# A change to a kernel

A Trainium2 kernel in Tile for eight cores. Each change is traced through the code before it is run; then its result is given, and at the end why.

## The inputs

From the reference program:

~~~python
kernel_name = 'mk_xattn_seq_d2_seqx_r4_fa158f'
~~~

The reference program's inputs, by name, type and shape, before any split over the cores:

~~~text
x: bfloat16 [64, 256, 256]
ctx_1024: bfloat16 [64, 77, 256]
L0_xattn_wq: bfloat16 [256, 1024]
L0_xattn_wk: bfloat16 [256, 1024]
L0_xattn_wv: bfloat16 [256, 1024]
L0_xattn_wo: bfloat16 [1024, 256]
L0_xattn_norm_w: bfloat16 [256]
L1_xattn_mq_w: bfloat16 [16, 256, 16]
L1_xattn_mq_b: bfloat16 [16, 16]
L1_xattn_mk_w: bfloat16 [16, 256, 16]
L1_xattn_mk_b: bfloat16 [16, 16]
L1_xattn_mv_w: bfloat16 [16, 256, 16]
L1_xattn_mv_b: bfloat16 [16, 16]
L1_xattn_m_proj_w: bfloat16 [256, 256]
L1_xattn_m_proj_b: bfloat16 [256]
L1_xattn_cq_w: bfloat16 [16, 256, 16]
L1_xattn_cq_b: bfloat16 [16, 16]
L1_xattn_ck_w: bfloat16 [16, 256, 16]
L1_xattn_ck_b: bfloat16 [16, 16]
L1_xattn_cv_w: bfloat16 [16, 256, 16]
L1_xattn_cv_b: bfloat16 [16, 16]
L1_xattn_c_proj_w: bfloat16 [256, 256]
L1_xattn_c_proj_b: bfloat16 [256]
L1_xattn_f_w1: bfloat16 [256, 1024]
L1_xattn_f_b1: bfloat16 [1024]
L1_xattn_f_w2: bfloat16 [1024, 256]
L1_xattn_f_b2: bfloat16 [256]
L1_xattn_ln1_g: bfloat16 [256]
L1_xattn_ln1_b: bfloat16 [256]
L1_xattn_ln2_g: bfloat16 [256]
L1_xattn_ln2_b: bfloat16 [256]
L1_xattn_ln3_g: bfloat16 [256]
L1_xattn_ln3_b: bfloat16 [256]
~~~

## The kernel

This version passes the check below.

~~~python
from contextlib import ExitStack
from concourse import mybir
import concourse.bass as bass
BF = mybir.dt.bfloat16
F32 = mybir.dt.float32
A = mybir.AluOpType
AF = mybir.ActivationFunctionType
AX = mybir.AxisListType
NEG = -1.0e30
NB = 8
SHIFT = 64.0
SAFE = 1.0e30
REST = (4, 7, 11, 20, 28, 40)
ORDER = (
    "0000101111022000012200210101100021100011001110311110222231220331400221344402223001422110223312031125"
    "0342550551002410441401000225311332513024214303411413502330332144423144044105513600246360122031204711"
    "2331505222153516000403120111123451234425536774535445567275275223665624332643257747343233542222645366"
    "2345674355674473746767776546667377467374533463576347634544663455333345673456677545544446777645665766"
    "5765767666577576557657775656757655556756676667767666676777777777"
)
def input_shard_spec():
    c = ("core_a", "core_b", "hbm")
    return {"x": (c, None, None), "ctx_1024": (c, None, None)}
def kernel(tc, ins, outs):
    nc = tc.nc
    out = outs[0]
    x_in, ctx_in = ins["x"], ins["ctx_1024"]
    L0 = lambda n: ins["L0_xattn_" + n]
    L1 = lambda n: ins["L1_xattn_" + n]
    with ExitStack() as outer:
        cp = outer.enter_context(tc.sbuf_pool(name="const", bufs=1))
        inner = ExitStack()
        psc = inner.enter_context(tc.psum_pool(name="sc", bufs=2))
        pmm = inner.enter_context(tc.psum_pool(name="mm", bufs=4))
        wp = inner.enter_context(tc.sbuf_pool(name="work", bufs=2))
        def mm_tile(dtype=F32):
            return pmm.tile([128, 512 if dtype == F32 else 1024], dtype, name="mm", tag="mm")
        def evac(eng, dst, src, bias=None, scale=None, relu=False):
            if eng == "v":
                if scale is not None and bias is not None:
                    nc.vector.tensor_scalar(dst, src, scale, bias, op0=A.mult, op1=A.add)
                elif scale is not None:
                    nc.vector.tensor_scalar(dst, src, scale, None, op0=A.mult)
                elif bias is not None and relu:
                    nc.vector.tensor_scalar(dst, src, bias, 0.0, op0=A.add, op1=A.max)
                elif bias is not None:
                    nc.vector.tensor_scalar(dst, src, bias, None, op0=A.add)
                else:
                    nc.vector.tensor_copy(dst, src)
            else:
                kw = {}
                if scale is not None:
                    kw["scale"] = scale
                if bias is not None:
                    kw["bias"] = bias
                func = AF.Relu if relu else (AF.Identity if kw else AF.Copy)
                nc.scalar.activation(dst, src, func, **kw)
        K = {}
        wp_p = [3]
        aw = {}
        voff = {}
        SC = lambda: psc.tile([128, 2, 512], F32, name="sc", tag="sc")
        def load_w(eng, ap, kt, n, name):
            t = cp.tile([128, kt, n], BF, name=name)
            eng.dma_start(out=t[:], in_=ap.rearrange("(p k) n -> p k n" if kt == 2 else "(k p) n -> p k n", p=128))
            return t
        def load_hw(eng, ap, name):
            t = cp.tile([128, 16, 2, 16], BF, name=name) if name[-1] == "v" else wp.tile([128, 16, 2, 16], BF, name=name, tag="qu", bufs=7)
            eng.dma_start(out=t[:].rearrange("p h k d -> p h (k d)"), in_=ap.rearrange("h (p k) d -> p h (k d)", k=2))
            return t
        def load_pw(eng, ap, name):
            t = cp.tile([128, 2, 256], BF, name=name)
            eng.dma_start(out=t[:], in_=ap.rearrange("(k p) n -> p k n", p=128))
            return t
        def vgroup(pre, i):
            fl = lambda k: (f"{pre}{k}b", L1(f"{pre}{k}_b").rearrange("h d -> (h d)"), 2)
            return [(f"g{i}", L1(f"ln{i}_g"), 2), (f"b{i}", L1(f"ln{i}_b"), 2), fl("q"), fl("k"), fl("v")]
        vecs = [("nw", L0("norm_w"), 2)] + vgroup("m", 1) + vgroup("c", 2)
        vecs += [("g3", L1("ln3_g"), 2), ("b3", L1("ln3_b"), 2), ("fb1", L1("f_b1"), 8)]
        nvec = sum(n for _, _, n in vecs)
        vec_bf = cp.tile([128, nvec], BF, name="vec_bf")
        vec = cp.tile([128, nvec], F32, name="vec")
        off = 0
        for name, ap, n in vecs:
            voff[name] = off
            off += n
        V = lambda name, k: vec[:, voff[name] + k : voff[name] + k + 1]
        def load_vec(eng, i):
            name, ap, n = vecs[i]
            pat = "(p k) -> p k" if name[0] in "gn" or name in ("b1", "b2", "b3") else "(k p) -> p k"
            eng.dma_start(out=vec_bf[:, voff[name] : voff[name] + n], in_=ap.rearrange(pat, p=128))
        x_tiles = {}
        def load_x(b):
            t = wp.tile([128, 2, 256], BF, name="xbf", tag="xbf", bufs=4)
            nc.sync.dma_start(out=t[:], in_=x_in[b].rearrange("(j q) d -> q j d", q=128))
            x_tiles[b] = t
        ident = cp.tile([128, 128], BF, name="ident")
        nc.gpsimd.memset(ident[:], 1.0)
        nc.gpsimd.affine_select(out=ident[:], in_=ident[:], pattern=[[-1, 128]], compare_op=A.is_equal, fill=0.0, base=0, channel_multiplier=1)
        mhalf = cp.tile([128, 4], F32, name="mhalf")
        nc.vector.memset(mhalf[:], -0.5)
        load_x(0)
        load_x(1)
        load_x(2)
        ctx_n = cp.tile([77, 8, 256], BF, name="ctx_n")
        nc.scalar.dma_start(out=ctx_n[:], in_=ctx_in.rearrange("b k d -> k b d"))
        wk = load_w(nc.sync, L0("wk"), 2, 1024, "wk")
        load_vec(nc.scalar, 0)
        wq = load_w(nc.sync, L0("wq"), 2, 1024, "wq")
        wv = load_w(nc.scalar, L0("wv"), 2, 1024, "wv")
        K["wo"] = load_w(nc.sync, L0("wo"), 8, 256, "wo")
        rowb = cp.tile([1, 3, 256], BF, name="rowb")
        for i, pre in enumerate("mc"):
            for k in range(5):
                load_vec(nc.sync, 1 + 5 * i + k)
            for k in "qkv":
                aw[pre + k] = load_hw(nc.sync, L1(pre + k + "_w"), "w_" + pre + k)
            aw[pre + "p"] = load_pw(nc.sync, L1(pre + "_proj_w"), "w_" + pre + "p")
            nc.sync.dma_start(out=rowb[:, i, :], in_=L1(pre + "_proj_b").rearrange("(o n) -> o n", o=1))
        for k in range(11, 14):
            load_vec(nc.sync, k)
        K["f1"] = load_w(nc.sync, L1("f_w1"), 2, 1024, "f1")
        K["f2"] = load_w(nc.sync, L1("f_w2"), 8, 256, "f2")
        nc.sync.dma_start(out=rowb[:, 2, :], in_=L1("f_b2").rearrange("(o n) -> o n", o=1))
        va0 = []
        for i in range(3):
            t = cp.tile([77, 16, 65], BF, name=f"va0{i}")
            nc.vector.memset(t[:, :, 64:65], 1.0)
            va0.append(t)
        ctxT = cp.tile([128, 2, 616], BF, name="ctxT")
        def setup_ctx():
            for k in range(2):
                ps = mm_tile(BF)
                for b in range(8):
                    nc.tensor.transpose(ps[:, b * 128 : b * 128 + 77], ctx_n[:, b, k::2], ident[:77, :77])
                (nc.scalar.copy if k else nc.vector.tensor_copy)(ctxT[:, k, :].rearrange("p (b c) -> p b c", c=77), ps[:].rearrange("p (b c) -> p b c", c=128)[:, :, 0:77])
        def setup_rest():
            for nm, n in (("m", 256), ("c", 77)):
                K["qs_" + nm] = [cp.tile([128, 4, 256], BF, name=f"qs_{nm}{i}") for i in range(3)]
                K["ks_" + nm] = [cp.tile([128, 4, n], BF, name=f"ks_{nm}{i}") for i in range(3)]
            K["va_m"] = [cp.tile([128, 2, 16, 17], BF, name=f"vam{i}") for i in range(3)]
            K["va_c"] = [cp.tile([77, 16, 17], BF, name=f"vac{i}") for i in range(3)]
            for i in range(3):
                nc.vector.memset(K["qs_m"][i][:], 0.0)
                nc.gpsimd.memset(K["ks_m"][i][:], 1.0)
            yield
            ones_row = cp.tile([1, 128], BF, name="ones_row")
            nc.gpsimd.memset(ones_row[:], 1.0)
            K["brow"] = brow = cp.tile([128, 3, 256], F32, name="brow")
            mkS = cp.tile([128, 4, 128], BF, name="mkS")
            mkN = cp.tile([16, 128], BF, name="mkN")
            i32r = cp.tile([128, 32], BF, name="i32r")
            i16r = cp.tile([16, 16, 16], BF, name="i16r")
            bmask = cp.tile([128, 8, 16], BF, name="bmask")
            K["mkS"], K["mkN"], K["i32r"], K["i16r"], K["bmask"] = mkS, mkN, i32r, i16r, bmask
            nc.vector.memset(mkS[:], 0.0)
            nc.vector.memset(mkN[:], 0.0)
            for t in (i32r, i16r, bmask):
                nc.vector.memset(t[:], 1.0)
            nc.gpsimd.affine_select(out=mkN[:], in_=mkN[:], pattern=[[1, 128]], compare_op=A.is_ge, fill=NEG, base=0, channel_multiplier=-1)
            nc.gpsimd.affine_select(out=i16r[:], in_=i16r[:], pattern=[[0, 16], [-1, 16]], compare_op=A.is_equal, fill=0.0, base=0, channel_multiplier=1)
            nc.gpsimd.affine_select(out=bmask[:], in_=bmask[:], pattern=[[-16, 8], [0, 16]], compare_op=A.is_ge, fill=0.0, base=0, channel_multiplier=1)
            nc.gpsimd.affine_select(out=bmask[:], in_=bmask[:], pattern=[[16, 8], [0, 16]], compare_op=A.is_ge, fill=0.0, base=15, channel_multiplier=-1)
            for h in range(4):
                sl = slice(32 * h, 32 * h + 32)
                nc.gpsimd.affine_select(out=mkS[sl], in_=mkS[sl], pattern=[[32, 4], [-1, 128]], compare_op=A.is_ge, fill=NEG, base=0, channel_multiplier=1)
                nc.gpsimd.affine_select(out=i32r[sl], in_=i32r[sl], pattern=[[-1, 32]], compare_op=A.is_equal, fill=0.0, base=0, channel_multiplier=1)
            yield
            for i in range(3):
                nc.vector.memset(K["va_m"][i][:, :, :, 16:17], 1.0)
                nc.vector.memset(K["va_c"][i][:, :, 16:17], 1.0)
                nc.vector.memset(K["qs_c"][i][:], 0.0)
                nc.gpsimd.memset(K["ks_c"][i][:], 1.0)
            yield
            nc.vector.tensor_copy(vec[:, 2:12], vec_bf[:, 2:12])
            bvb = cp.tile([128, 4, 128], BF, name="bvb")
            def pack(pre):
                for k in "qk":
                    w = cp.tile([128, 2, 256], BF, name="pk_" + pre + k)
                    nc.gpsimd.tensor_copy(w[:].rearrange("p k (h d) -> p h k d", d=16), aw[pre + k][:])
                    aw[pre + k] = w
            def row(i):
                if i < 2:
                    for k in range(2):
                        nc.vector.tensor_copy(bvb[:, 2 * i + k, :], V("mc"[i] + "vb", k).to_broadcast([128, 128]))
                ps = mm_tile()
                nc.tensor.matmul(ps[:, 0:256], lhsT=ones_row[:], rhs=rowb[:, i, :], start=True, stop=(i == 2))
                if i < 2:
                    for k in range(2):
                        nc.tensor.matmul(ps[:, 0:256], lhsT=bvb[:, 2 * i + k, :], rhs=aw["mc"[i] + "p"][:, k, :], start=False, stop=(k == 1))
                nc.vector.tensor_copy(brow[:, i, :], ps[:, 0:256])
            pack("m")
            yield
            row(0)
            yield
            pack("c")
            nc.vector.tensor_copy(vec[:, 12:], vec_bf[:, 12:])
            row(1)
            row(2)
            yield
        def transpose_in(xh, gname, bname):
            xT = wp.tile([128, 2, 256], BF, name="xT", tag="xT", bufs=4)
            ps = mm_tile(BF)
            for k in range(2):
                for tt in range(2):
                    nc.tensor.transpose(ps[:, k * 256 + tt * 128 : k * 256 + tt * 128 + 128], xh[:, tt, k::2], ident[:])
            for k in range(2):
                evac("a" if k else "v", xT[:, k, :], ps[:, k * 256 : k * 256 + 256], scale=V(gname, k), bias=None if bname is None else V(bname, k))
            return xT
        def stats(x):
            st = wp.tile([128, 2, 6], F32, name="st", tag="st", bufs=4)
            mv = wp.tile([128, 2, 2], F32, name="mv", tag="mv", bufs=4)
            for tt in range(2):
                nc.vector.bn_stats(st[:, tt, :], x[:, tt, :])
                nc.vector.bn_aggr(mv[:, tt, :], st[:, tt, :])
            return mv
        def rstd_of(v, eps):
            r = wp.tile([128, 2], F32, name="rstd", tag="rstd", bufs=4)
            t = wp.tile([128, 2], F32, name="rstd_a", tag="rstd_a", bufs=4)
            nc.vector.tensor_scalar(t[:], v, eps, None, op0=A.add)
            nc.gpsimd.tensor_tensor(r[:], t[:], mhalf[:, 0:2], op=A.pow)
            return r
        def layer_norm_h(x):
            mv = stats(x)
            r = rstd_of(mv[:, :, 1], 1e-5)
            xh = wp.tile([128, 2, 256], BF, name="xh", tag="xh", bufs=4)
            for tt in range(2):
                nc.vector.tensor_scalar(xh[:, tt, :], x[:, tt, :], mv[:, tt, 0:1], r[:, tt : tt + 1], op0=A.subtract, op1=A.mult)
            return xh
        def spread(src, dsts, n):
            for dst in dsts:
                for t in range(2):
                    nc.sync.dma_start(
                        out=dst[0::2].rearrange("p (m t) c -> p m t c", m=2)[:, :, t, :],
                        in_=src[64 * t : 64 * t + 64, :, :n],
                    )
        def sampled_c(qu, ku, qs, causal):
            kbd = wp.tile([128, 2, 8, 16], BF, name="kbd", tag="kbd", bufs=3)
            nc.gpsimd.tensor_tensor(
                kbd[:], ku[:, :, 0:16].unsqueeze(2).to_broadcast([128, 2, 8, 16]),
                K["bmask"][:].unsqueeze(1).to_broadcast([128, 2, 8, 16]), op=A.mult)
            yield (2, "m", 300, [("v", 600)], 300)
            negm = wp.tile([128, 2, 16], BF, name="negm", tag="negm", bufs=3)
            ps = mm_tile()
            for tt in range(2):
                cz = causal and tt == 0
                if cz:
                    nc.tensor.matmul(ps[:, 0:256], lhsT=K["mkN"][:], rhs=K["i16r"][:].rearrange("p h c -> p (h c)"), start=True, stop=False)
                for m in range(2):
                    o_ = tt * 256 + m * 128
                    nc.tensor.matmul(ps[:, o_ : o_ + 128], lhsT=qu[:, m, tt * 128 : tt * 128 + 128], rhs=kbd[:, m].rearrange("p h c -> p (h c)"), start=not cz, stop=(m == 1 or not cz))
            nc.vector.tensor_reduce(negm[:], ps[:].rearrange("p (t h c) -> p t h c", t=2, c=16), axis=AX.X, op=A.max, negate=True)
            yield (2, "m", 140, [("v", 340)], 3500)
            pt = mm_tile(BF)
            for tt in range(2):
                nc.tensor.transpose(pt[:16, tt * 128 : tt * 128 + 128], negm[:, tt, :], ident[:])
            ct = wp.tile([16, 256], BF, name="ct", tag="ct", bufs=3)
            nc.vector.tensor_scalar(ct[:], pt[:16, :256], -4.0 * SHIFT, None, op0=A.add)
            for s in range(4):
                nc.sync.dma_start(out=qs[1::32, s, :], in_=ct[4 * s : 4 * s + 4, :])
        def proj(oT, w, kt, res, res_dtype, tag):
            y = wp.tile([128, 2, 256], res_dtype, name=tag, tag="y" if tag == "y" else "xr", bufs=3 if tag == "y" else 5)
            ps = mm_tile()
            for t in range(2):
                for k in range(kt):
                    nc.tensor.matmul(ps[:, t * 256 : t * 256 + 256], lhsT=oT[:, k, t * 128 : t * 128 + 128], rhs=w[:, k, :], start=(k == 0), stop=(k == kt - 1))
            nc.vector.tensor_tensor(y[:], ps[:].rearrange("p (t d) -> p t d", t=2), res[:], op=A.add)
            return y
        def add_row(x, i):
            xb = wp.tile([128, 2, 256], F32, name="xb", tag="xb", bufs=4)
            nc.gpsimd.tensor_tensor(xb[:], x[:], K["brow"][:, i, :].unsqueeze(1).to_broadcast([128, 2, 256]), op=A.add)
            return xb
        recs = cp.tile([128, NB, 96], F32, name="recs")
        def norm_out(ps, nh, w, dst, b, c0):
            rec = recs[:, b, c0 : c0 + nh]
            v = ps[:, : nh * (w + 1)].rearrange("p (h c) -> p h c", c=w + 1)
            nc.vector.reciprocal(rec, v[:, :, w])
            nc.vector.tensor_tensor(dst, v[:, :, 0:w], rec.unsqueeze(2).to_broadcast([128, nh, w]), op=A.mult)
        flag_i = cp.tile([1, 1], mybir.dt.int32, name="flag_i")
        crossed = []
        def share_flag():
            lim = cp.tile([128, 2], F32, name="lim")
            flat = recs[:].rearrange("p b c -> p (b c)")
            nc.vector.tensor_reduce(lim[:, 0:1], flat, axis=AX.X, op=A.max)
            nc.vector.tensor_reduce(lim[:, 1:2], flat, axis=AX.X, op=A.min)
            bad = cp.tile([128, 2], F32, name="bad")
            nc.vector.tensor_scalar(bad[:, 0:1], lim[:, 0:1], SAFE, None, op0=A.is_gt)
            nc.vector.tensor_scalar(bad[:, 1:2], lim[:, 1:2], 1.0 / SAFE, None, op0=A.is_lt)
            mine = cp.tile([128, 16], BF, name="mine")
            every = cp.tile([128, 8, 16], BF, name="every")
            nc.vector.tensor_tensor(mine[:], bad[:, 0:1].to_broadcast([128, 16]), bad[:, 1:2].to_broadcast([128, 16]), op=A.add)
            with tc.collective(replica_groups=[list(range(8))], shared_outs=[every[:]], sems=1) as cc:
                (recv,) = cc.sems
                inc = cc.remote_dma_broadcast_einops(every[:], mine[:], remote_sem=recv, repeat="R p f -> S p R f")
                cc.wait_inc(recv, inc, acquire=[every[:]])
            ones_c = cp.tile([128, 1], BF, name="ones_c")
            nc.gpsimd.memset(ones_c[:], 1.0)
            ps = mm_tile()
            nc.tensor.matmul(ps[0:1, 0:128], lhsT=ones_c[:], rhs=every[:].rearrange("p r f -> p (r f)"), start=True, stop=True)
            tot = cp.tile([1, 1], F32, name="tot")
            nc.vector.tensor_reduce(tot[:], ps[0:1, 0:128], axis=AX.X, op=A.add)
            nc.vector.tensor_copy(flag_i[:], tot[:])
        def attn_out_T(o):
            oT = wp.tile([128, 2, 256], BF, name="oT", tag="oT", bufs=3)
            ps = mm_tile(BF)
            for k in range(2):
                for tt in range(2):
                    nc.tensor.transpose(ps[:, k * 256 + tt * 128 : k * 256 + tt * 128 + 128], o[:, tt, k * 128 : k * 128 + 128], ident[:])
            evac("a", oT[:].rearrange("p k c -> p (k c)"), ps[:, :512])
            return oT
        def proj_qk(w, src, n, bname, eng):
            u = wp.tile([128, 2, 256], BF, name="qu", tag="qu", bufs=7)
            ps = mm_tile()
            for m in range(2):
                for k in range(2):
                    nc.tensor.matmul(ps[:, m * 256 : m * 256 + n], lhsT=w[:, k, m * 128 : m * 128 + 128], rhs=src[:, k, :], start=(k == 0), stop=(k == 1))
            for m in range(2):
                evac(eng, u[:, m, :n], ps[:, m * 256 : m * 256 + n], bias=V(bname, m))
            return u
        def batch(b):
            i2 = b % 3
            x0 = x_tiles[b]
            if 3 <= b + 2 < NB:
                load_x(b + 2)
            csl = slice(b * 77, b * 77 + 77)
            yield 0
            yield (1, "", 0, [("v", 1000), ("p", 900), ("v", 420)], 500)
            mv = stats(x0)
            ms = wp.tile([128, 2], F32, name="ms", tag="ms")
            nc.vector.tensor_tensor(ms[:], mv[:, :, 0], mv[:, :, 0], op=A.mult)
            nc.vector.tensor_tensor(ms[:], ms[:], mv[:, :, 1], op=A.add)
            r = rstd_of(ms[:], 1e-6)
            xh = wp.tile([128, 2, 256], BF, name="xh", tag="xh", bufs=4)
            for tt in range(2):
                nc.vector.tensor_scalar(xh[:, tt, :], x0[:, tt, :], r[:, tt : tt + 1], None, op0=A.mult)
            if b == 0:
                setup_ctx()
            kT = wp.tile([128, 8, 77], BF, name="kT", tag="kT")
            for m0, nm in ((0, 6), (6, 2)):
                yield (0, "m", 80 * nm, [("a", 40 + 70 * nm)], 300)
                ps = mm_tile()
                for i in range(nm):
                    m = m0 + i
                    for k in range(2):
                        nc.tensor.matmul(ps[:, i * 77 : i * 77 + 77], lhsT=wk[:, k, m * 128 : m * 128 + 128], rhs=ctxT[:, k, csl], start=(k == 0), stop=(k == 1))
                evac("a", kT[:, m0 : m0 + nm, :].rearrange("p m c -> p (m c)"), ps[:, : nm * 77])
            va = va0[i2]
            for n in range(2):
                yield (0, "m", 530, [("v", 600)], 300)
                ps = mm_tile()
                for k in range(2):
                    nc.tensor.matmul(ps[:77, :], lhsT=ctxT[:, k, csl], rhs=wv[:, k, n * 512 : n * 512 + 512], start=(k == 0), stop=(k == 1))
                evac("v", va[:, n * 8 : n * 8 + 8, 0:64], ps[:77, :].rearrange("p (h d) -> p h d", d=64))
            yield (1, "m", 300, [("v", 320), ("a", 400)], 300)
            if b == 0:
                nc.vector.tensor_copy(vec[:, 0:2], vec_bf[:, 0:2])
            xT = transpose_in(xh, "nw", None)
            qT = wp.tile([128, 8, 256], BF, name="qT", tag="big8", bufs=5)
            for m2 in range(4):
                yield (m2 == 0, "m", 530, [("a", 480 if b >= 0 else 0)], 300)
                ps = mm_tile()
                for mi in range(2):
                    m = 2 * m2 + mi
                    for k in range(2):
                        nc.tensor.matmul(ps[:, mi * 256 : mi * 256 + 256], lhsT=wq[:, k, m * 128 : m * 128 + 128], rhs=xT[:, k, :], start=(k == 0), stop=(k == 1))
                evac("a", qT[:, 2 * m2 : 2 * m2 + 2, :].rearrange("p m c -> p (m c)"), ps[:])
            PT = wp.tile([128, 16, 256], BF, name="PT", tag="P", bufs=3)[:77]
            for g in range(4):
                yield (g == 0, "s", 270, [("a", 910)], 300)
                s = SC()
                for mi in range(2):
                    m = 2 * g + mi
                    for r_ in range(2):
                        sl = slice(64 * r_, 64 * r_ + 64)
                        nc.tensor.matmul(s[:77, r_, mi * 256 : mi * 256 + 256], lhsT=kT[sl, m, :], rhs=qT[sl, m, :], start=True, stop=True)
                nc.scalar.activation(
                    PT[:, 4 * g : 4 * g + 4, :].rearrange("p (m r) c -> p r m c", r=2),
                    s[:77].rearrange("p r (m c) -> p r m c", m=2), AF.Exp)
            oT0 = wp.tile([128, 8, 256], BF, name="oT0", tag="big8", bufs=5)
            for tt in range(2):
                o = wp.tile([128, 16, 64], BF, name="o0", tag="o0")
                for h0, nh in ((0, 6), (6, 5), (11, 5)):
                    yield (tt + h0 == 0, "m", 35 * nh, [("v", 620)], 300)
                    ps = mm_tile()
                    for i in range(nh):
                        nc.tensor.matmul(ps[:, i * 65 : i * 65 + 65], lhsT=PT[:, h0 + i, tt * 128 : tt * 128 + 128], rhs=va[:, h0 + i, :], start=True, stop=True)
                    norm_out(ps, nh, 64, o[:, h0 : h0 + nh, :], b, 16 * tt + h0)
                yield (2, "m", 540, [("a", 910)], 300)
                ps = mm_tile(BF)
                of = o[:].rearrange("p h d -> p (h d)")
                for m in range(8):
                    nc.tensor.transpose(ps[:, m * 128 : m * 128 + 128], of[:, m * 128 : m * 128 + 128], ident[:])
                evac("a", oT0[:, :, tt * 128 : tt * 128 + 128], ps[:].rearrange("p (m c) -> p m c", c=128))
            yield (1, "m", 2100, [("v", 610)], 300)
            x1 = proj(oT0, K["wo"], 8, x0, F32, "x1")
            yield 1
            yield (1, "", 0, [("v", 830), ("p", 800), ("v", 650)], 300)
            xh = layer_norm_h(x1)
            x1b = add_row(x1, 0)
            yield (1, "m", 300, [("v", 320), ("a", 400)], 300)
            xT = transpose_in(xh, "g1", "b1")
            qs, ks = K["qs_m"][i2], K["ks_m"][i2]
            yield (1, "m", 530, [("v", 760)], 300)
            qu = proj_qk(aw["mq"], xT, 256, "mqb", "v")
            spread(qu, [qs], 256)
            yield (0, "m", 530, [("a", 720), ("p", 400)], 300)
            ku = proj_qk(aw["mk"], xT, 256, "mkb", "a")
            spread(ku, [ks], 256)
            yield from sampled_c(qu, ku, qs, True)
            yield (0, "m", 530, [("v", 600)], 300)
            vm = K["va_m"][i2]
            ps = mm_tile()
            for t in range(2):
                for k in range(2):
                    nc.tensor.matmul(ps[:, t * 256 : t * 256 + 256], lhsT=xT[:, k, t * 128 : t * 128 + 128], rhs=aw["mv"][:, :, k, :], start=(k == 0), stop=(k == 1))
            evac("v", vm[:, :, :, 0:16], ps[:].rearrange("p (t h d) -> p t h d", t=2, d=16))
            mkS, i32r = K["mkS"], K["i32r"]
            P0 = wp.tile([128, 16, 384], BF, name="P0", tag="P0", bufs=2)
            for s_ in range(4):
                yield (s_ == 0, "ss", 420, [("a", 1390)], 300)
                ts = [SC(), SC()]
                for kt in range(2):
                    nq = 256 - 128 * kt
                    o0 = 256 * kt
                    for h in range(4):
                        sl = slice(32 * h, 32 * h + 32)
                        nc.tensor.matmul(ts[h // 2][:, h % 2, o0 : o0 + nq], lhsT=ks[sl, s_, kt * 128 : kt * 128 + 128], rhs=qs[sl, s_, kt * 128 : 256], start=True, stop=False)
                    for i in range(4):
                        o_ = o0 + 32 * i
                        for h in range(4):
                            sl = slice(32 * h, 32 * h + 32)
                            nc.tensor.matmul(ts[h // 2][:, h % 2, o_ : o_ + 32], lhsT=mkS[sl, i, :], rhs=i32r[sl, :], start=False, stop=(i == 3))
                for g in range(2):
                    h0 = 4 * s_ + 2 * g
                    nc.scalar.activation(P0[:, h0 : h0 + 2, :], ts[g][:, :, 0:384], AF.Exp, scale=0.25)
            o = wp.tile([128, 2, 256], BF, name="o1", tag="o1", bufs=3)
            for j in range(2):
                yield (j == 0, "m", 400 + 400 * j, [("v", 620)], 300)
                ps = mm_tile()
                for h in range(16):
                    nc.tensor.matmul(ps[:, h * 17 : h * 17 + 17], lhsT=P0[:, h, j * 128 : j * 128 + 128], rhs=vm[:, 0, h, :], start=True, stop=(j == 0))
                    if j:
                        nc.tensor.matmul(ps[:, h * 17 : h * 17 + 17], lhsT=P0[:, h, 256:384], rhs=vm[:, 1, h, :], start=False, stop=True)
                norm_out(ps, 16, 16, o[:, j, :].rearrange("p (h d) -> p h d", d=16), b, 32 + 16 * j)
            yield (1, "m", 300, [("a", 480)], 300)
            oT = attn_out_T(o)
            yield (1, "m", 530, [("v", 610)], 300)
            x2 = proj(oT, aw["mp"], 2, x1b, F32, "x2")
            yield 2
            yield (1, "", 0, [("v", 830), ("p", 800), ("v", 650)], 300)
            xh = layer_norm_h(x2)
            x2b = add_row(x2, 1)
            qs, ks = K["qs_c"][i2], K["ks_c"][i2]
            yield (0, "m", 160, [("v", 320)], 4500)
            ku = proj_qk(aw["ck"], ctxT[:, :, csl], 77, "ckb", "v")
            spread(ku, [ks], 77)
            yield (0, "m", 270, [("v", 330)], 300)
            vc = K["va_c"][i2]
            ps = mm_tile()
            for k in range(2):
                nc.tensor.matmul(ps[:77, 0:256], lhsT=ctxT[:, k, csl], rhs=aw["cv"][:, :, k, :], start=(k == 0), stop=(k == 1))
            evac("v", vc[:, :, 0:16], ps[:77, 0:256].rearrange("p (h d) -> p h d", d=16))
            yield (1, "m", 300, [("v", 320), ("a", 400)], 300)
            xT = transpose_in(xh, "g2", "b2")
            yield (1, "m", 530, [("a", 720), ("p", 400)], 300)
            qu = proj_qk(aw["cq"], xT, 256, "cqb", "a")
            spread(qu, [qs], 256)
            yield from sampled_c(qu, ku, qs, False)
            PC = wp.tile([128, 16, 256], BF, name="PC", tag="P", bufs=3)[:77]
            for s2 in range(2):
                yield (s2 == 0, "ss", 270, [("a", 1810)], 300)
                ts = [SC(), SC()]
                for si in range(2):
                    for h in range(4):
                        sl = slice(32 * h, 32 * h + 32)
                        nc.tensor.matmul(ts[h // 2][:77, h % 2, si * 256 : si * 256 + 256], lhsT=ks[sl, 2 * s2 + si, :], rhs=qs[sl, 2 * s2 + si, :], start=True, stop=True)
                for g in range(2):
                    nc.scalar.activation(
                        PC[:].rearrange("p (s h) c -> p h s c", h=4)[:, 2 * g : 2 * g + 2, 2 * s2 : 2 * s2 + 2, :],
                        ts[g][:77].rearrange("p h (s c) -> p h s c", s=2), AF.Exp, scale=0.25)
            o = wp.tile([128, 2, 256], BF, name="o1", tag="o1", bufs=3)
            for tt in range(2):
                yield (tt == 0, "m", 400, [("v", 620)], 300)
                ps = mm_tile()
                for h in range(16):
                    nc.tensor.matmul(ps[:, h * 17 : h * 17 + 17], lhsT=PC[:, h, tt * 128 : tt * 128 + 128], rhs=vc[:, h, :], start=True, stop=True)
                norm_out(ps, 16, 16, o[:, tt, :].rearrange("p (h d) -> p h d", d=16), b, 64 + 16 * tt)
            yield (1, "m", 300, [("a", 480)], 300)
            oT = attn_out_T(o)
            yield (1, "m", 530, [("v", 610)], 300)
            x3 = proj(oT, aw["cp"], 2, x2b, F32, "x3")
            crossed.append(b)
            yield 3
            yield (1, "", 0, [("v", 830), ("p", 800), ("v", 650)], 300)
            xh = layer_norm_h(x3)
            x3b = add_row(x3, 2)
            if len(crossed) == NB:
                flush(NB - 2)
                share_flag()
                crossed.append(-1)
            yield (1, "m", 300, [("v", 320), ("a", 400)], 300)
            xT = transpose_in(xh, "g3", "b3")
            hT = wp.tile([128, 8, 256], BF, name="hT", tag="big8", bufs=5)
            for m2 in range(4):
                yield (m2 == 0, "m", 530, [("v", 390), ("a", 360)], 300)
                ps = mm_tile()
                for mi in range(2):
                    m = 2 * m2 + mi
                    for k in range(2):
                        nc.tensor.matmul(ps[:, mi * 256 : mi * 256 + 256], lhsT=K["f1"][:, k, m * 128 : m * 128 + 128], rhs=xT[:, k, :], start=(k == 0), stop=(k == 1))
                for mi in range(2):
                    m = 2 * m2 + mi
                    evac("a" if mi else "v", hT[:, m, :], ps[:, mi * 256 : mi * 256 + 256], bias=V("fb1", m), relu=True)
            yield (1, "m", 2100, [("v", 610)], 300)
            y = proj(hT, K["f2"], 8, x3b, BF, "y")
            done[b] = (y, now[0])
        def gather_store(y, b, pre):
            if b >= NB - 2:
                every = wp.tile([128, 8, 2, 256], BF, name="every_y", tag="P", bufs=wp_p[0])
                with tc.collective(replica_groups=[list(range(8))], shared_outs=[every[:]], sems=1) as cc:
                    (recv,) = cc.sems
                    inc = cc.remote_dma_broadcast_einops(
                        every[:].rearrange("p r t d -> p r (t d)"), y[:].rearrange("p t d -> p (t d)"),
                        remote_sem=recv, repeat="R p f -> S p R f")
                    cc.wait_inc(recv, inc, acquire=[every[:]])
                for t in range(2):
                    nc.sync.dma_start(out=out.rearrange("(r b) (t p) d -> b t p r d", r=8, p=128)[b, t], in_=every[:, :, t, :])
                return
            gath = nc.dram_tensor(f"{pre}{b}", [8, 2, 128, 256], BF)
            with tc.collective(replica_groups=[list(range(8))], shared_outs=[gath[:]], sems=1) as cc:
                (recv,) = cc.sems
                inc = cc.remote_dma_broadcast_einops(
                    gath[:].rearrange("r t p d -> r p t d"), y[:],
                    remote_sem=recv, repeat="R p t d -> S R p t d")
                cc.wait_inc(recv, inc, acquire=[gath[:]])
            nc.sync.dma_start(
                out=out.rearrange("(r b) (c q) d -> b r c (q d)", r=8, c=16)[b],
                in_=gath[:].rearrange("r t (c q) d -> r (t c) (q d)", c=8))
        rest = setup_rest()
        streams = {}
        now = [0]
        done = {}
        def flush(last, wait=0):
            for b in sorted(done):
                if b <= last and now[0] - done[b][1] >= wait:
                    gather_store(done.pop(b)[0], b, "gath")
        def advance(b):
            d = next(streams[b], None)
            while isinstance(d, int):
                d = next(streams[b], None)
        for n, c in enumerate(ORDER):
            b = int(c)
            if b not in streams:
                streams[b] = batch(b)
                advance(b)
            now[0] = n
            advance(b)
            flush(NB - 3, 25)
            if n in REST:
                next(rest)
        flush(NB)
        inner.close()
        flag = nc.values_load(flag_i[0:1, 0:1], min_val=0, max_val=128 * 256)
        F = {}
        def robust_setup():
            for nm, n in (("m", 256), ("c", 77)):
                F["k0_" + nm] = wp.tile([128, 4, n], BF, name="k0_" + nm, bufs=1)
                nc.vector.memset(F["k0_" + nm][:], 0.0)
            F["negc0"] = wp.tile([128, 2, 128], BF, name="negc0", bufs=1)
            nc.vector.memset(F["negc0"][:], 0.0)
            F["sel"] = sel = wp.tile([128, 16, 77], BF, name="sel", bufs=1)
            F["mkN"] = mkN = wp.tile([128, 4, 128], BF, name="mkNf", bufs=1)
            nc.vector.memset(sel[:], 1.0)
            nc.vector.memset(mkN[:], 0.0)
            for r in range(2):
                sl = slice(64 * r, 64 * r + 64)
                nc.gpsimd.affine_select(out=sel[sl], in_=sel[sl], pattern=[[-1, 16], [0, 77]], compare_op=A.is_equal, fill=0.0, base=0, channel_multiplier=1)
            for h in range(4):
                sl = slice(32 * h, 32 * h + 32)
                nc.gpsimd.affine_select(out=mkN[sl], in_=mkN[sl], pattern=[[-32, 4], [1, 128]], compare_op=A.is_ge, fill=NEG, base=0, channel_multiplier=-1)
        def put_c(negc, qs):
            ps = mm_tile(BF)
            for tt in range(2):
                nc.tensor.transpose(ps[:16, tt * 128 : tt * 128 + 128], negc[:, tt, :], ident[:])
            ct = wp.tile([16, 256], BF, name="ct", tag="ct", bufs=3)
            nc.vector.tensor_copy(ct[:], ps[:16, :256])
            for s in range(4):
                nc.sync.dma_start(out=qs[1::32, s, :], in_=ct[4 * s : 4 * s + 4, :])
        def robust(b):
            i2 = 0
            load_x(b)
            x0 = x_tiles[b]
            csl = slice(b * 77, b * 77 + 77)
            mv = stats(x0)
            ms = wp.tile([128, 2], F32, name="ms", tag="ms")
            nc.vector.tensor_tensor(ms[:], mv[:, :, 0], mv[:, :, 0], op=A.mult)
            nc.vector.tensor_tensor(ms[:], ms[:], mv[:, :, 1], op=A.add)
            r = rstd_of(ms[:], 1e-6)
            xh = wp.tile([128, 2, 256], BF, name="xh", tag="xh", bufs=4)
            for tt in range(2):
                nc.vector.tensor_scalar(xh[:, tt, :], x0[:, tt, :], r[:, tt : tt + 1], None, op0=A.mult)
            kT = wp.tile([128, 8, 77], BF, name="kT", tag="kT")
            for m0, nm in ((0, 6), (6, 2)):
                ps = mm_tile()
                for i in range(nm):
                    m = m0 + i
                    for k in range(2):
                        nc.tensor.matmul(ps[:, i * 77 : i * 77 + 77], lhsT=wk[:, k, m * 128 : m * 128 + 128], rhs=ctxT[:, k, csl], start=(k == 0), stop=(k == 1))
                evac("a", kT[:, m0 : m0 + nm, :].rearrange("p m c -> p (m c)"), ps[:, : nm * 77])
            va = va0[i2]
            for n in range(2):
                ps = mm_tile()
                for k in range(2):
                    nc.tensor.matmul(ps[:77, :], lhsT=ctxT[:, k, csl], rhs=wv[:, k, n * 512 : n * 512 + 512], start=(k == 0), stop=(k == 1))
                evac("v", va[:, n * 8 : n * 8 + 8, 0:64], ps[:77, :].rearrange("p (h d) -> p h d", d=64))
            xT = transpose_in(xh, "nw", None)
            qT = wp.tile([128, 8, 256], BF, name="qT", tag="big8", bufs=3)
            for m2 in range(4):
                ps = mm_tile()
                for mi in range(2):
                    m = 2 * m2 + mi
                    for k in range(2):
                        nc.tensor.matmul(ps[:, mi * 256 : mi * 256 + 256], lhsT=wq[:, k, m * 128 : m * 128 + 128], rhs=xT[:, k, :], start=(k == 0), stop=(k == 1))
                evac("a", qT[:, 2 * m2 : 2 * m2 + 2, :].rearrange("p m c -> p (m c)"), ps[:])
            negc = F["negc0"]
            for tt in range(2):
                for half in range(2):
                    s = SC()
                    for mi in range(4):
                        m = half * 4 + mi
                        for r_ in range(2):
                            sl = slice(64 * r_, 64 * r_ + 64)
                            nc.tensor.matmul(s[:, r_, mi * 77 : mi * 77 + 77], lhsT=qT[sl, m, tt * 128 : tt * 128 + 128], rhs=kT[sl, m, :], start=True, stop=True)
                    nc.vector.tensor_reduce(
                        negc[:, tt, half * 8 : half * 8 + 8].rearrange("p (m r) -> p r m", r=2),
                        s[:, :, 0:308].rearrange("p r (m c) -> p r m c", c=77),
                        axis=AX.X, op=A.max, negate=True)
            nc.vector.tensor_copy(negc[:, :, 64:80], negc[:, :, 0:16])
            cT = wp.tile([128, 256], BF, name="cT", tag="cT")
            ps = mm_tile(BF)
            for tt in range(2):
                nc.tensor.transpose(ps[:, tt * 128 : tt * 128 + 128], negc[:, tt, :], ident[:])
            evac("v", cT[:], ps[:, :256])
            PT = wp.tile([128, 16, 256], BF, name="PT", tag="P", bufs=2)[:77]
            for g in range(4):
                s = SC()
                for mi in range(2):
                    m = 2 * g + mi
                    for r_ in range(2):
                        sl = slice(64 * r_, 64 * r_ + 64)
                        nc.tensor.matmul(s[:77, r_, mi * 256 : mi * 256 + 256], lhsT=F["sel"][sl, 2 * m + r_, :], rhs=cT[sl, :], start=True, stop=False)
                    for r_ in range(2):
                        sl = slice(64 * r_, 64 * r_ + 64)
                        nc.tensor.matmul(s[:77, r_, mi * 256 : mi * 256 + 256], lhsT=kT[sl, m, :], rhs=qT[sl, m, :], start=False, stop=True)
                nc.scalar.activation(
                    PT[:, 4 * g : 4 * g + 4, :].rearrange("p (m r) c -> p r m c", r=2),
                    s[:77].rearrange("p r (m c) -> p r m c", m=2), AF.Exp)
            oT0 = wp.tile([128, 8, 256], BF, name="oT0", tag="big8", bufs=3)
            for tt in range(2):
                o = wp.tile([128, 16, 64], BF, name="o0", tag="o0")
                for h0, nh in ((0, 6), (6, 5), (11, 5)):
                    ps = mm_tile()
                    for i in range(nh):
                        nc.tensor.matmul(ps[:, i * 65 : i * 65 + 65], lhsT=PT[:, h0 + i, tt * 128 : tt * 128 + 128], rhs=va[:, h0 + i, :], start=True, stop=True)
                    norm_out(ps, nh, 64, o[:, h0 : h0 + nh, :], b, 16 * tt + h0)
                ps = mm_tile(BF)
                of = o[:].rearrange("p h d -> p (h d)")
                for m in range(8):
                    nc.tensor.transpose(ps[:, m * 128 : m * 128 + 128], of[:, m * 128 : m * 128 + 128], ident[:])
                evac("a", oT0[:, :, tt * 128 : tt * 128 + 128], ps[:].rearrange("p (m c) -> p m c", c=128))
            x1 = proj(oT0, K["wo"], 8, x0, F32, "x1")
            xh = layer_norm_h(x1)
            x1b = add_row(x1, 0)
            xT = transpose_in(xh, "g1", "b1")
            qs, ks, k0 = K["qs_m"][i2], K["ks_m"][i2], F["k0_m"]
            spread(proj_qk(aw["mq"], xT, 256, "mqb", "a"), [qs], 256)
            spread(proj_qk(aw["mk"], xT, 256, "mkb", "a"), [k0, ks], 256)
            vm = K["va_m"][i2]
            ps = mm_tile()
            for t in range(2):
                for k in range(2):
                    nc.tensor.matmul(ps[:, t * 256 : t * 256 + 256], lhsT=xT[:, k, t * 128 : t * 128 + 128], rhs=aw["mv"][:, :, k, :], start=(k == 0), stop=(k == 1))
            evac("v", vm[:, :, :, 0:16], ps[:].rearrange("p (t h d) -> p t h d", t=2, d=16))
            mkN, mkS, i32r = F["mkN"], K["mkS"], K["i32r"]
            n3 = wp.tile([128, 16, 3], F32, name="n3", tag="n3")
            for s_ in range(4):
                ts = [SC(), SC()]
                for j in range(2):
                    nk = 128 + 128 * j
                    o0 = 128 * j
                    for h in range(4):
                        sl = slice(32 * h, 32 * h + 32)
                        nc.tensor.matmul(ts[h // 2][:, h % 2, o0 : o0 + nk], lhsT=qs[sl, s_, j * 128 : j * 128 + 128], rhs=k0[sl, s_, 0:nk], start=True, stop=False)
                    for i in range(4):
                        o_ = 256 * j + 32 * i
                        for h in range(4):
                            sl = slice(32 * h, 32 * h + 32)
                            nc.tensor.matmul(ts[h // 2][:, h % 2, o_ : o_ + 32], lhsT=mkN[sl, i, :], rhs=i32r[sl, :], start=False, stop=(i == 3))
                for g in range(2):
                    h0 = 4 * s_ + 2 * g
                    nc.vector.tensor_reduce(n3[:, h0 : h0 + 2, :], ts[g][:, :, 0:384].rearrange("p h (b c) -> p h b c", b=3), axis=AX.X, op=A.max, negate=True)
            negm = wp.tile([128, 2, 16], BF, name="negm", tag="negm")
            nc.vector.tensor_copy(negm[:, 0, :], n3[:, :, 0])
            nc.vector.tensor_tensor(negm[:, 1, :], n3[:, :, 1], n3[:, :, 2], op=A.min)
            put_c(negm, qs)
            P0 = wp.tile([128, 16, 384], BF, name="P0", tag="P0", bufs=2)
            for s_ in range(4):
                ts = [SC(), SC()]
                for kt in range(2):
                    nq = 256 - 128 * kt
                    o0 = 256 * kt
                    for h in range(4):
                        sl = slice(32 * h, 32 * h + 32)
                        nc.tensor.matmul(ts[h // 2][:, h % 2, o0 : o0 + nq], lhsT=ks[sl, s_, kt * 128 : kt * 128 + 128], rhs=qs[sl, s_, kt * 128 : 256], start=True, stop=False)
                    for i in range(4):
                        o_ = o0 + 32 * i
                        for h in range(4):
                            sl = slice(32 * h, 32 * h + 32)
                            nc.tensor.matmul(ts[h // 2][:, h % 2, o_ : o_ + 32], lhsT=mkS[sl, i, :], rhs=i32r[sl, :], start=False, stop=(i == 3))
                for g in range(2):
                    h0 = 4 * s_ + 2 * g
                    nc.scalar.activation(P0[:, h0 : h0 + 2, :], ts[g][:, :, 0:384], AF.Exp, scale=0.25)
            o = wp.tile([128, 2, 256], BF, name="o1", tag="o1", bufs=3)
            for j in range(2):
                ps = mm_tile()
                for h in range(16):
                    nc.tensor.matmul(ps[:, h * 17 : h * 17 + 17], lhsT=P0[:, h, j * 128 : j * 128 + 128], rhs=vm[:, 0, h, :], start=True, stop=(j == 0))
                    if j:
                        nc.tensor.matmul(ps[:, h * 17 : h * 17 + 17], lhsT=P0[:, h, 256:384], rhs=vm[:, 1, h, :], start=False, stop=True)
                norm_out(ps, 16, 16, o[:, j, :].rearrange("p (h d) -> p h d", d=16), b, 32 + 16 * j)
            oT = attn_out_T(o)
            x2 = proj(oT, aw["mp"], 2, x1b, F32, "x2")
            xh = layer_norm_h(x2)
            x2b = add_row(x2, 1)
            qs, ks, k0 = K["qs_c"][i2], K["ks_c"][i2], F["k0_c"]
            spread(proj_qk(aw["ck"], ctxT[:, :, csl], 77, "ckb", "v"), [k0, ks], 77)
            vc = K["va_c"][i2]
            ps = mm_tile()
            for k in range(2):
                nc.tensor.matmul(ps[:77, 0:256], lhsT=ctxT[:, k, csl], rhs=aw["cv"][:, :, k, :], start=(k == 0), stop=(k == 1))
            evac("v", vc[:, :, 0:16], ps[:77, 0:256].rearrange("p (h d) -> p h d", d=16))
            xT = transpose_in(xh, "g2", "b2")
            spread(proj_qk(aw["cq"], xT, 256, "cqb", "a"), [qs], 256)
            negm = wp.tile([128, 2, 16], BF, name="negm", tag="negm")
            for s2 in range(2):
                ts = [SC(), SC()]
                for si in range(2):
                    for tt in range(2):
                        o_ = (2 * si + tt) * 77
                        for h in range(4):
                            sl = slice(32 * h, 32 * h + 32)
                            nc.tensor.matmul(ts[h // 2][:, h % 2, o_ : o_ + 77], lhsT=qs[sl, 2 * s2 + si, tt * 128 : tt * 128 + 128], rhs=k0[sl, 2 * s2 + si, :], start=True, stop=True)
                for g in range(2):
                    nc.vector.tensor_reduce(
                        negm[:].rearrange("p t (s h) -> p h s t", h=4)[:, 2 * g : 2 * g + 2, 2 * s2 : 2 * s2 + 2, :],
                        ts[g][:, :, 0:308].rearrange("p h (s t c) -> p h s t c", s=2, t=2),
                        axis=AX.X, op=A.max, negate=True)
            put_c(negm, qs)
            PC = wp.tile([128, 16, 256], BF, name="PC", tag="P", bufs=2)[:77]
            for s2 in range(2):
                ts = [SC(), SC()]
                for si in range(2):
                    for h in range(4):
                        sl = slice(32 * h, 32 * h + 32)
                        nc.tensor.matmul(ts[h // 2][:77, h % 2, si * 256 : si * 256 + 256], lhsT=ks[sl, 2 * s2 + si, :], rhs=qs[sl, 2 * s2 + si, :], start=True, stop=True)
                for g in range(2):
                    nc.scalar.activation(
                        PC[:].rearrange("p (s h) c -> p h s c", h=4)[:, 2 * g : 2 * g + 2, 2 * s2 : 2 * s2 + 2, :],
                        ts[g][:77].rearrange("p h (s c) -> p h s c", s=2), AF.Exp, scale=0.25)
            o = wp.tile([128, 2, 256], BF, name="o1", tag="o1", bufs=3)
            for tt in range(2):
                ps = mm_tile()
                for h in range(16):
                    nc.tensor.matmul(ps[:, h * 17 : h * 17 + 17], lhsT=PC[:, h, tt * 128 : tt * 128 + 128], rhs=vc[:, h, :], start=True, stop=True)
                norm_out(ps, 16, 16, o[:, tt, :].rearrange("p (h d) -> p h d", d=16), b, 64 + 16 * tt)
            oT = attn_out_T(o)
            x3 = proj(oT, aw["cp"], 2, x2b, F32, "x3")
            xh = layer_norm_h(x3)
            x3b = add_row(x3, 2)
            xT = transpose_in(xh, "g3", "b3")
            hT = wp.tile([128, 8, 256], BF, name="hT", tag="big8", bufs=3)
            for m2 in range(4):
                ps = mm_tile()
                for mi in range(2):
                    m = 2 * m2 + mi
                    for k in range(2):
                        nc.tensor.matmul(ps[:, mi * 256 : mi * 256 + 256], lhsT=K["f1"][:, k, m * 128 : m * 128 + 128], rhs=xT[:, k, :], start=(k == 0), stop=(k == 1))
                for mi in range(2):
                    m = 2 * m2 + mi
                    evac("a", hT[:, m, :], ps[:, mi * 256 : mi * 256 + 256], bias=V("fb1", m), relu=True)
            y = proj(hT, K["f2"], 8, x3b, BF, "y")
            gather_store(y, b, "again")
        with tc.If(flag > 0):
            with (
                tc.psum_pool(name="sc_f", bufs=2) as psc,
                tc.psum_pool(name="mm_f", bufs=4) as pmm,
                tc.sbuf_pool(name="work_f", bufs=2) as wp,
            ):
                wp_p[0] = 2
                robust_setup()
                for b in range(NB):
                    robust(b)
~~~

## The check

Each version is built for the chip and then run in the instruction-level simulator with its race detector on. The run must end, and the outputs must be finite and agree with the reference within bounds. A version can fail by a data race, a semaphore race, a deadlock, NaN or inf, wrong values, a read of memory that it has not written, or a refusal by the build. The simulator fills memory that was never written with NaN and refuses most reads of bytes that still belong to an earlier tile. Tile gives a tile its slot at its first write; tiles of one tag take their slots in the order in which the code first writes them, while other ready work may be reordered; a deadlock over slots is found when the kernel is built.

## Change 1, to the kernel above

~~~diff
--- before.py
+++ after.py
@@ -12,11 +12,11 @@
 SAFE = 1.0e30
 REST = (4, 7, 11, 20, 28, 40)
 ORDER = (
-    "0000101111022000012200210101100021100011001110311110222231220331400221344402223001422110223312031125"
-    "0342550551002410441401000225311332513024214303411413502330332144423144044105513600246360122031204711"
-    "2331505222153516000403120111123451234425536774535445567275275223665624332643257747343233542222645366"
-    "2345674355674473746767776546667377467374533463576347634544663455333345673456677545544446777645665766"
-    "5765767666577576557657775656757655556756676667767666676777777777"
+    "1111100000222220100000000111120003333311110000222201110111104444412222010015555503222100222233331140"
+    "0001211221111333324444000220000444411205555512233310111022224446666603333131004444314100555511302243"
+    "0207777733112041222130000555133210111124123333442455556224454444666675225777723352326666325533344222"
+    "2324533455666777744435555777666633477774647643373446367366744554645456633333377555474444666657747777"
+    "5566566666557776557657776556775667555557666667767766666777777777"
 )
 def input_shard_spec():
     c = ("core_a", "core_b", "hbm")
~~~

### Trace

1. The diff has one hunk: the five string lines of `ORDER`. It alters the order in which `for n, c in enumerate(ORDER)` creates and advances the eight `batch(b)` generators. No tile, tag, shape or semaphore line changes. The trace order of every instruction inside `batch` moves relative to the others, and so do the one-off blocks guarded by `if b == 0`, the `REST` steps and the flushes. The first characters go from `00001011...` to `1111100000222220100000000111...`.

2. What one character does. On a first occurrence, `streams[b] = batch(b)` is followed by `advance(b)`. That passes `yield 0` (an int) and stops at the tuple `yield (1, "", 0, ...)`. A second `advance(b)` follows after `now[0] = n`. So the first occurrence also runs stats, `rstd_of`, `xh`, the `if b == 0:` test and the `kT` creation, and stops at the first `yield (0, "m", 80 * nm, ...)`. Each later occurrence runs one section.

3. First trips by hand.
 - n=0, b=1: `load_x(3)` is issued since 3 <= 3 < 8; `x_tiles[1]` exists from the preamble. `if b == 0: setup_ctx()` is false.
 - n=1, b=1: the first `kT` group, 6 m values times 2 k values.
 - n=2: the second `kT` group.
 - n=3 and n=4: the two `va` halves; after n=4, `next(rest)` runs.
 - n=5, b=0: batch 0 is created and runs up to its `kT` yield, with `setup_ctx()` inside.

4. Question: who writes `ctxT` before n=1? The n=1 matmul is `rhs=ctxT[:, k, csl]` with csl = 77..154. The only writer is in `setup_ctx`: `(nc.scalar.copy if k else nc.vector.tensor_copy)(ctxT[:, k, :]...`. Before the loop there is only `ctxT = cp.tile([128, 2, 616], BF, name="ctxT")`, with no memset and no DMA. `setup_ctx` has one call site, under `if b == 0:`, reached at n=5. The old string began with 0, so the call ran at its n=0 and preceded every `ctxT` read. Now 12 matmuls at n=1, 4 at n=2, and 2 each at n=3 and n=4 (`lhsT=ctxT[:, k, csl]`) are traced ahead of the write.

5. Could reordering rescue this? Dependencies come from access history in trace order. The reads at n=1..4 have no earlier writer, so they wait for no write; the copies at n=5 become writes after reads and are held behind them. Other ready work may move, but this pair has an order, and it is the wrong one. At the reads, `ctxT` has not had its first write, so it has not even been given a slot. The bytes are unwritten, NaN in the simulator.

6. The other guarded write: `if b == 0: nc.vector.tensor_copy(vec[:, 0:2], vec_bf[:, 0:2])` lies in the `xT` section. Batch 0 runs n=5 (start), 6 and 7 (`kT`), 8 and 9 (`va`), then n=15 is its `xT` section. Batch 1 resumes at n=16, the second character of `010...`, and reads `V("nw", k)` there. Batch 2 stops at n=14 with its `va` halves done. Here writer precedes reader.

7. `REST` work: sections run at n = 4, 7, 11, 20, 28, 40. `vec[:, 2:12]` and `pack("m")` come at n=20. Batch 0 at n=15 is at `xT`, at 17..20 in `qT`, at 21..24 in the scores, and then still needs eight output sections and the `x1` projection before `g1`. The `m` constants therefore precede their reads.

8. `x_tiles`: batch 3 first appears at n=32, after batch 1 loaded tile 3; batch 4 follows batch 2, 5 follows 3, 6 follows 4 and 7 follows 5 in the string. No missing key shows. Ring depths such as `xbf` with 4 slots are stressed differently, but any stall there would come behind the unwritten read.

9. Weighing: the `ctxT` read before its only write is certain on every schedule and sits in the first few sections. If it were let through, NaN would spread through `kT` into batch 1's scores; a refusal at build time is another possible face of the same fault, since the tile has no slot. A read of never-written memory is the direct description, so the forecast is failure of that kind.

Verdict before the run: it reads memory that it has not written, or goes out of bounds (chance of passing: 2 in 100).

### Result

The version read memory that it had not written, or went out of bounds.

~~~text
concourse.bass_interp.WorkerFailure: Worker process crashed during simulation: 1 (exit code 1), 2 (exit code 1), 4 (exit code 1), 5 (exit code 1), 6 (exit code 1), 7 (exit code 1), 8 (exit code 1)
Worker 1 raised RuntimeError: Attempt to read data for sbuf tensor ctxT_173 (id: 32) accessed memory that's uninitialized
(The other workers' errors are in this exception's `raised`, and on stderr.)
~~~

## Trying a fix

Step 4 found it: `ctxT_173` is `ctxT`, read by batch 1 before `setup_ctx`. The first batch started must run it. Likewise `va0[0]` is rewritten by batch 3 at n=36, before batch 0's reads at n=43 to 45, so a fourth copy is due.

~~~diff
--- before.py
+++ after.py
@@ -103,5 +103,5 @@
         load_x(1)
         load_x(2)
-        ctx_n = cp.tile([77, 8, 256], BF, name="ctx_n")
+        ctx_n = wp.tile([128, 8, 256], BF, name="ctx_n", tag="big8", bufs=5)[:77]
         nc.scalar.dma_start(out=ctx_n[:], in_=ctx_in.rearrange("b k d -> k b d"))
         wk = load_w(nc.sync, L0("wk"), 2, 1024, "wk")
@@ -124,5 +124,5 @@
         nc.sync.dma_start(out=rowb[:, 2, :], in_=L1("f_b2").rearrange("(o n) -> o n", o=1))
         va0 = []
-        for i in range(3):
+        for i in range(4):
             t = cp.tile([77, 16, 65], BF, name=f"va0{i}")
             nc.vector.memset(t[:, :, 64:65], 1.0)
@@ -334,7 +334,7 @@
             for tt in range(2):
                 nc.vector.tensor_scalar(xh[:, tt, :], x0[:, tt, :], r[:, tt : tt + 1], None, op0=A.mult)
-            if b == 0:
+            if len(streams) == 1:
                 setup_ctx()
-            kT = wp.tile([128, 8, 77], BF, name="kT", tag="kT")
+            kT = wp.tile([128, 8, 77], BF, name="kT", tag="kT", bufs=3)
             for m0, nm in ((0, 6), (6, 2)):
                 yield (0, "m", 80 * nm, [("a", 40 + 70 * nm)], 300)
@@ -345,5 +345,5 @@
                         nc.tensor.matmul(ps[:, i * 77 : i * 77 + 77], lhsT=wk[:, k, m * 128 : m * 128 + 128], rhs=ctxT[:, k, csl], start=(k == 0), stop=(k == 1))
                 evac("a", kT[:, m0 : m0 + nm, :].rearrange("p m c -> p (m c)"), ps[:, : nm * 77])
-            va = va0[i2]
+            va = va0[b % 4]
             for n in range(2):
                 yield (0, "m", 530, [("v", 600)], 300)
@@ -559,4 +559,7 @@
             if n in REST:
                 next(rest)
+        for b in streams:
+            for _ in streams[b]:
+                pass
         flush(NB)
         inner.close()
~~~

`len(streams) == 1` holds only in the first start, so `ctxT` is written before n=1. Four `va0` copies keep each batch's values until its last read; three `kT` slots cover three open batches. `ctx_n` moves into `big8`: the 4096 bytes saved outweigh the 2080 and about 1248 added. The loop before `flush(NB)` finishes any generator that `ORDER` leaves short. Slot stalls remain the risk: `xb` and `xh` reach five live tiles against four slots near n=216 and n=228. Chance of passing: 80 in 100.

The patched version passed the check.

The run confirms that the whole patch passes; it was not run on a chip. It cures the `ctxT` fault and keeps the new `ORDER`. No run tested alone the fourth `va0` copy, the third `kT` slot, the move of `ctx_n` or the closing loop, so none is proven needed. It adds SBUF for `va0` and `kT`, less than the move of `ctx_n` frees. The remaining `if b == 0:` on `vec[:, 0:2]` still depends on batch 0 reaching `xT` first.

## Why change 1 failed

Tile takes its dependencies from the order of tracing, so a guarded sole writer traced after its readers cannot supply them. That rule comes from the code and the settled behaviour of Tile. Before the change, the leading 0 of `ORDER` protected these lines.

A chip would be harmed: the matmuls would use leftover SBUF bytes as context (not run).

The trace in hindsight. Steps 2 to 4 decided it, and their section counts hold.

Step 8 is false in "batch 3 first appears at n=32": n=30 to 32 are `000`, so the first 3 is at n=33. Its ordering conclusion still holds.

Step 9's possible build refusal did not come: the build accepted the program, and the simulator refused the read of a named SBUF tensor. Step 8 left the ring depths uncounted. Its "any stall there would come behind the unwritten read" is also false: a deadlock over slots is found when the kernel is built, before the simulator makes any read.

The trace also did not compare batches that share a buffer through `b % 3`. By the code, batch 3 rewrites `va0[0]` while batch 0 still has three output sections that read it to trace. The patched version gives `va0` four copies, but no run showed this fault by itself.

To carry over. When a change permutes the order in which generators are traced, find each one-off write guarded by a particular index, such as `if b == 0:`, and check that this index still runs it before any other batch reads the tile. Then check each buffer shared by index modulo a count: its last read for one batch must be traced before the next sharer's first write.
